# Transformer layer: cross-attention, quantized attention, sparse attention, ternary feed-forward

A Trainium2 kernel in raw Bass, and a series of changes to it. Each change is traced through the code, then its result is given.

The kernel runs token projections with attention, then a cross-attention block with hand-placed semaphores, an output projection, a sparse pairwise attention and a feed-forward layer with ternary weights. Many matmul operands are split into a rounded `hi` part and a `lo` remainder, so ScalarE, GpSimd or VectorE writes `hi`, another pass subtracts, and PE accumulates the products in PSUM. In the other stages `Line` gives each compute engine one counting semaphore: `did` increments it and returns a mark, and `need` makes an engine wait for a mark, skipping `None` and waits it has already made. The Trainium skill's page "TensorE: Matmul & The Clock Gate" states that matmuls start and complete in program order, so a PE mark covers all earlier PE matmuls. Tiles opened on an inner `ExitStack` give their bytes back when it closes, and marks or barriers must order whatever is written there next.

## The inputs

The reference program's inputs, by name, type and shape:

~~~text
x: float32 [8, 64, 512]
ctx_2048: float32 [8, 1601, 512]
L0_xattn_ln_w: float32 [512]
L0_xattn_ln_b: float32 [512]
L0_xattn_wq: float32 [2048, 512]
L0_xattn_wq_scale: float32 []
L0_xattn_q_in_scale: float32 [512]
L0_xattn_wqx: float32 [2048, 512]
L0_xattn_wqx_scale: float32 []
L0_xattn_qx_in_scale: float32 [512]
L0_xattn_wk: float32 [1024, 512]
L0_xattn_wk_scale: float32 []
L0_xattn_k_in_scale: float32 [512]
L0_xattn_wv: float32 [1024, 512]
L0_xattn_wv_scale: float32 []
L0_xattn_v_in_scale: float32 [512]
L0_xattn_w_kv_x: float32 [2048, 512]
L0_xattn_qln_w: float32 [128]
L0_xattn_qln_b: float32 [128]
L0_xattn_kln_w: float32 [128]
L0_xattn_kln_b: float32 [128]
L0_xattn_qxln_w: float32 [128]
L0_xattn_qxln_b: float32 [128]
L0_xattn_kxln_w: float32 [128]
L0_xattn_kxln_b: float32 [128]
L0_xattn_wproj: float32 [512, 4096]
L0_xattn_proj_w_scale: float32 []
L0_xattn_proj_in_scale: float32 []
L0_xattn_proj_smooth: float32 [4096]
L0_attn_gamma: float32 [512]
L0_attn_beta: float32 [512]
L0_attn_W1: float32 [128, 512]
L0_attn_b1: float32 [128]
L0_attn_W2: float32 [64, 128]
L0_attn_b2: float32 [64]
L0_attn_W3: float32 [1, 64]
L0_attn_b3: float32 [1]
L0_attn_Wqkv: float32 [192, 512]
L0_attn_bqkv: float32 [192]
L0_attn_Wout: float32 [512, 64]
L0_attn_bout: float32 [512]
L0_ffn_w1: float32 [2048, 512]
L0_ffn_b1: float32 [2048]
L0_ffn_w2: float32 [512, 2048]
L0_ffn_b2: float32 [512]
~~~

## The kernel

This version passes the check below. Parts that the changes do not touch are left out, as marked.

~~~python
from contextlib import ExitStack
import concourse.bass as bass
from concourse import mybir
P = 128
F32 = mybir.dt.float32
F32R = mybir.dt.float32r
BF16 = mybir.dt.bfloat16
FP8 = mybir.dt.float8e4
ALU = mybir.AluOpType
ACT = mybir.ActivationFunctionType
AX = mybir.AxisListType
EPS = 1e-5
SCALE = float(P) ** -0.5
ds = bass.ds
def cross_attention(nc, sems, ctx_t, ctx_n, q_dram, row_dram, wk_dram, wv_dram, rstd_dram, out_dram, ident_dram):
    B, SK, E = ctx_n.shape
    KP = ctx_t.shape[3]
    G = q_dram.shape[1]
    C = E // P
    NT = -(-SK // P)
    LAST = SK - (NT - 1) * P
    NG = -(-NT // 4)
    THIRD = KP // 3
    CH = [(0, 402), (402, 400), (802, 400), (1202, 400)]
    T0 = 3 * C
    PIECES = T0 + NT
    RING = 5
    assert KP % 6 == 0 and KP == CH[-1][0] + CH[-1][1] and PIECES % RING == 0 and G % 2 == 0
    NSTEP = B * G
    PE, DVE, ACT_, POOL, SP = nc.tensor, nc.vector, nc.scalar, nc.gpsimd, nc.sync
    with ExitStack() as stack:
        def sb(name, shape, dt=F32):
            return stack.enter_context(nc.sbuf_tensor(name, shape, dt))
        def ps(name, shape):
            return stack.enter_context(nc.psum_tensor(name, shape, F32))
        def sem(name):
            return sems.enter_context(nc.semaphore(name))
# ... lines 38 to 82 left out
        u_ps = ps("u_ps", [P, 512])
        s_const = sem("s_const")
        s_ident = sem("s_ident")
        s_stage = [sem(f"s_stage{r}") for r in range(RING)]
        s_hi = {ACT_: sem("s_hi_act"), DVE: sem("s_hi_dve")}
        s_lo = {POOL: sem("s_lo_pool"), DVE: sem("s_lo_dve")}
        s_wkin, s_wvin = sem("s_wkin"), sem("s_wvin")
        s_qin = [sem("s_qin0"), sem("s_qin1")]
        s_wkh, s_wk = sem("s_wkh"), sem("s_wk")
        s_wvh, s_wv = sem("s_wvh"), sem("s_wv")
        s_qh, s_q = sem("s_qh"), sem("s_q")
        s_kx = sem("s_kx")
        s_kxh, s_kxl = sem("s_kxh"), sem("s_kxl")
# ... lines 96 to 101 left out
        s_exp, s_inv = sem("s_exp"), sem("s_inv")
        s_t, s_pth, s_ptl = sem("s_t"), sem("s_pth"), sem("s_ptl")
        s_u, s_ue = sem("s_u"), sem("s_ue")
        s_utr, s_uth, s_utl = sem("s_utr"), sem("s_uth"), sem("s_utl")
        s_o, s_oe = sem("s_o"), sem("s_oe")
        s_out = [sem("s_out0"), sem("s_out1")]
        s_carry = {SP: sem("s_carry_sp"), POOL: sem("s_carry_pool"), DVE: sem("s_carry_dve")}
        def wait(eng, s, value):
            if not (isinstance(value, int) and value <= 0):
                eng.wait_ge(s, value)
                if not isinstance(value, int) and eng in (SP, POOL):
                    eng.sem_inc(s_carry[eng], 1)
        def hi_engine(k):
            return ACT_
        def lo_engine(k):
            return DVE
        def upto(engine_of, eng, k):
            return sum(engine_of(i) is eng for i in range(k + 1))
        def wait_split(eng, b, k):
            for who, s in s_lo.items():
                wait(eng, s, b * upto(lo_engine, who, PIECES - 1) + upto(lo_engine, who, k))
        def load_piece(b, k):
            bb, kk = (b, k - RING) if k >= RING else (b - 1, k - RING + PIECES)
            who = lo_engine(kk)
            wait(SP, s_lo[who], bb * upto(lo_engine, who, PIECES - 1) + upto(lo_engine, who, kk))
            if k < T0:
                third, c = divmod(k, C)
                src, dst = ctx_t[b, c, :, third * THIRD:(third + 1) * THIRD], stage[:, k % RING, :]
            else:
                t = k - T0
                rows = P if t < NT - 1 else LAST
                src, dst = ctx_n[b, t * P:t * P + rows, :], stage[0:rows, k % RING, 0:E]
            SP.dma_start(dst, src).then_inc(s_stage[k % RING], 16)
        def load_wk(n, g):
            wait(SP, s_wk, n)
            SP.dma_start(wk_raw[:], wk_dram[:, g, :, :]).then_inc(s_wkin, 16)
# ... lines 138 to 140 left out
        def load_q(n, b, g):
            wait(SP, s_q, n - 1)
            wait(SP, s_bias, n - 1)
            SP.dma_start(q_raw[:, g % 2, 0:P], q_dram[b, g, :, :]).then_inc(s_qin[g % 2], 16)
            SP.dma_start(q_raw[:, g % 2, P:P + 1], row_dram[b, g, :].rearrange("(r a) -> r a", a=1)).then_inc(s_qin[g % 2], 16)
        def split_piece(b, k):
            he, le = hi_engine(k), lo_engine(k)
            wait(he, s_stage[k % RING], 16 * (b * (PIECES // RING) + k // RING + 1))
            if k < T0:
                third, c = divmod(k, C)
                cols = slice(third * THIRD, (third + 1) * THIRD)
                users = [j for j in range(4) if CH[j][0] < cols.stop]
                wait(he, s_kx, b * G * 4 - (3 - users[-1]))
                src, hi, lo = stage[:, k % RING, :], ctxT_hi[:, c, cols], ctxT_lo[:, c, cols]
            else:
                t = k - T0
                rows = P if t < NT - 1 else LAST
                wait(he, s_u, b * G * NG - (NG - 1 - t // 4))
                src = stage[0:rows, k % RING, 0:E]
                hi, lo = ctxN_hi[0:rows, t, :], ctxN_lo[0:rows, t, :]
            if he is ACT_:
                ins = ACT_.activation(hi, src, ACT.Copy)
            else:
                ins = DVE.tensor_copy(hi, src)
            ins.then_inc(s_hi[he], 1)
            wait(le, s_hi[he], b * upto(hi_engine, he, PIECES - 1) + upto(hi_engine, he, k))
            le.tensor_tensor(lo, src, hi.bitcast(F32), ALU.subtract).then_inc(s_lo[le], 1)
        def split_wk(n, g):
            wait(POOL, s_wkin, 16 * (n + 1))
            wait(POOL, s_kx, 4 * (n - 1))
            POOL.tensor_scalar(wk_hi[:, g % 2, :, :], wk_raw[:], 1.0, None, ALU.mult).then_inc(s_wkh, 1)
            wait(POOL, s_wkh, n + 1)
            POOL.tensor_tensor(wk_lo[:, g % 2, :, :], wk_raw[:], wk_hi[:, g % 2, :, :].bitcast(F32),
                               ALU.subtract).then_inc(s_wk, 1)
        def split_wv(n):
            wait(POOL, s_wvin, 16 * (n + 1))
            wait(POOL, s_o, n)
            POOL.tensor_copy(wv_hi[:], wv_raw[:]).then_inc(s_wvh, 1)
            wait(POOL, s_wvh, n + 1)
            POOL.tensor_tensor(wv_lo[:], wv_raw[:], wv_hi[:].bitcast(F32), ALU.subtract).then_inc(s_wv, 1)
        def split_q(n, b, g):
            nth = b * (G // 2) + g // 2 + 1
            wait(POOL, s_qin[g % 2], 32 * nth)
            wait(POOL, s_sc, 4 * n)
            q = q_raw[:, g % 2, 0:P]
            POOL.tensor_copy(q_hi[:], q).then_inc(s_qh, 1)
            wait(POOL, s_qh, n + 1)
            POOL.tensor_tensor(q_lo[:], q, q_hi[:].bitcast(F32), ALU.subtract).then_inc(s_q, 1)
        def keys(n, b, g, j):
            c0, w = CH[j]
# ... lines 191 to 198 left out
            for i in range(C):
                for m, (lhs, rhs) in enumerate(((wk_hi, ctxT_hi), (wk_hi, ctxT_lo), (wk_lo, ctxT_hi))):
                    mm = PE.matmul(out, lhs[:, g % 2, i, :], rhs[:, i, c0:c0 + w],
                                   start=(i == 0 and m == 0), stop=(i == C - 1 and m == 2))
            mm.then_inc(s_kx, 1)
            wait(ACT_, s_kx, c + 1)
            if j == 0:
                wait(ACT_, s_sc, 4 * (n - 1))
            khi = kx_hi[:, g % 2, c0:c0 + w]
            ACT_.activation(khi, out, ACT.Copy).then_inc(s_kxh, 1)
            wait(ACT_, s_sql, c - 1)
            ACT_.activation(sq[:, c_par(j), 0:w], out, ACT.Square).then_inc(s_sq, 1)
            wait(DVE, s_sq, c + 1)
            DVE.tensor_tensor(kx_lo[:, g % 2, c0:c0 + w], out, khi.bitcast(F32),
                              ALU.subtract).then_inc(s_kxl, 1)
            wait(DVE, s_ssq, c - 1)
            DVE.tensor_copy(sq_hi[:, c_par(j), 0:w], sq[:, c_par(j), 0:w]).then_inc(s_sqh, 1)
            wait(DVE, s_sqh, c + 1)
            DVE.tensor_tensor(sq_lo[:, c_par(j), 0:w], sq[:, c_par(j), 0:w],
                              sq_hi[:, c_par(j), 0:w].bitcast(F32), ALU.subtract).then_inc(s_sql, 1)
        def c_par(j):
            return j % 2
        def key_squares(n, j):
# ... lines 222 to 226 left out
            PE.matmul(ssq_ps[:, 0:w], ones_r[:], sq_lo[:, c_par(j), 0:w],
                      start=False, stop=True).then_inc(s_ssq, 1)
            wait(ACT_, s_ssq, c + 1)
            if j == 0:
                wait(ACT_, s_col, 16 * n)
            ACT_.activation(ssq_row[0:1, c0:c0 + w], ssq_ps[0:1, 0:w], ACT.Copy,
                            scale=1.0 / P).then_inc(s_ssqe, 1)
        def key_rstd(n, b, g):
            wait(ACT_, s_ssqe, 4 * (n + 1))
            wait(ACT_, s_var, n)
            ACT_.dma_start(ssq_col[:], ssq_row[0:1, :]).then_inc(s_col, 16)
            wait(POOL, s_col, 16 * (n + 1))
            wait(POOL, s_pow, n)
            POOL.tensor_scalar(var_col[:], ssq_col[:], EPS, None, ALU.add).then_inc(s_var, 1)
            wait(POOL, s_var, n + 1)
            wait(POOL, s_rst, 16 * n)
            POOL.tensor_tensor(rstd_col[:], var_col[:], minus_half[:], ALU.pow).then_inc(s_pow, 1)
            wait(POOL, s_pow, n + 1)
            POOL.dma_start(rstd_dram[b, g, :].rearrange("(p t) -> p t", p=P), rstd_col[:]).then_inc(s_rst, 16)
        def spread_rstd(n, b, g):
            wait(SP, s_rst, 16 * (n + 1))
            wait(SP, s_ttr, 4 * n)
            SP.dma_start(rstd_bc[:], rstd_dram[b, g, 0:KP].partition_broadcast(P)).then_inc(s_bc, 16)
        def scores(n, g, j):
# ... lines 251 to 261 left out
            if j == 0:
                wait(DVE, s_bc, 16 * (n + 1))
                wait(DVE, s_t, NG * n)
            wait(DVE, s_sc, c + 1)
            DVE.sem_inc(s_carry[DVE], 1)
            DVE.tensor_tensor_reduce(prob[:, c0:c0 + v], sc_ps[:, c_par(j), 0:v], rstd_bc[:, c0:c0 + v],
                                     1.0, -3.0e38, ALU.mult, ALU.max, chunk_max[:, j:j + 1]).then_inc(s_ttr, 1)
        def softmax_bias(n, g):
            row_term = q_raw[:, g % 2, P:P + 1]
# ... lines 271 to 273 left out
            wait(DVE, s_max, n + 1)
            DVE.tensor_scalar(neg_bias[:], row_max[:], row_term, -SCALE, ALU.add, ALU.mult).then_inc(s_neg, 1)
            wait(DVE, s_neg, n + 1)
            wait(DVE, s_exp, n)
            DVE.scalar_tensor_tensor(exp_bias[:], row_term, SCALE, neg_bias[:], ALU.mult,
                                     ALU.add).then_inc(s_bias, 1)
        def exponentials(n):
            wait(ACT_, s_bias, n + 1)
            wait(ACT_, s_inv, n)
            ACT_.activation(prob[:, 0:SK], prob[:, 0:SK], ACT.Exp, bias=exp_bias[:, 0:1], scale=SCALE,
                            accum_out=row_sum[:]).then_inc(s_exp, 1)
        def tiles(t):
            return range(4 * t, min(4 * t + 4, NT))
        def prob_t(n, t):
# ... lines 288 to 301 left out
            hi, lo = pt_hi[0:rows, t % 2, 0:cols], pt_lo[0:rows, t % 2, 0:cols]
            wait(ACT_, s_t, d + 1)
            wait(ACT_, s_u, d - 1)
            ACT_.activation(hi, src, ACT.Copy).then_inc(s_pth, 1)
            wait(DVE, s_pth, d + 1)
            DVE.tensor_tensor(lo, src, hi.bitcast(F32), ALU.subtract).then_inc(s_ptl, 1)
        def values(n, b, g, t):
            d = NG * n + t
# ... lines 310 to 314 left out
            for k, y in enumerate(tiles(t)):
                w = P if y < NT - 1 else LAST
                for m, (lhs, rhs) in enumerate(((pt_hi, ctxN_hi), (pt_hi, ctxN_lo), (pt_lo, ctxN_hi))):
                    mm = PE.matmul(u_ps[:], lhs[0:w, t % 2, k * P:(k + 1) * P], rhs[0:w, y, :],
                                   start=(y == 0 and m == 0), stop=(y == NT - 1 and m == 2))
            mm.then_inc(s_u, 1)
        def value_norm(n):
            wait(DVE, s_exp, n + 1)
            wait(DVE, s_ue, n)
            DVE.reciprocal(inv_sum[:], row_sum[:]).then_inc(s_inv, 1)
            wait(ACT_, s_inv, n + 1)
            wait(ACT_, s_u, NG * (n + 1))
            wait(ACT_, s_utr, n)
            ACT_.activation(u_sb[:], u_ps[:], ACT.Copy, scale=inv_sum[:, 0:1]).then_inc(s_ue, 1)
        def value_t(n):
            wait(PE, s_ue, n + 1)
            wait(PE, s_ptl, NG * n + 3)
            for i in range(C):
                mm = PE.transpose(t_ps[:, 0, i * P:(i + 1) * P], u_sb[:, i * P:(i + 1) * P], ident[:])
            mm.then_inc(s_utr, 1)
            src = t_ps[:, 0, :].rearrange("p (i r) -> p i r", i=C)
            wait(ACT_, s_utr, n + 1)
            wait(ACT_, s_o, n)
            ACT_.activation(ut_hi[:], src, ACT.Copy).then_inc(s_uth, 1)
            wait(DVE, s_uth, n + 1)
            DVE.tensor_tensor(ut_lo[:], src, ut_hi[:].bitcast(F32), ALU.subtract).then_inc(s_utl, 1)
        def output(n, b, g):
            wait(PE, s_utl, n + 1)
            wait(PE, s_wv, n + 1)
            wait(PE, s_ptl, NG * n + 4)
            for i in range(C):
                for m, (lhs, rhs) in enumerate(((wv_hi, ut_hi), (wv_hi, ut_lo), (wv_lo, ut_hi))):
                    mm = PE.matmul(t_ps[:, 1, 0:P], lhs[:, i, :], rhs[:, i, :],
                                   start=(i == 0 and m == 0), stop=(i == C - 1 and m == 2))
            mm.then_inc(s_o, 1)
            wait(DVE, s_o, n + 1)
            wait(DVE, s_out[g % 2], 16 * (b * (G // 2) + g // 2))
            DVE.tensor_copy(o_sb[:, g % 2, :], t_ps[:, 1, 0:P]).then_inc(s_oe, 1)
            wait(SP, s_oe, n + 1)
            S = P // 2
            dst = out_dram[16 + 2 * g:18 + 2 * g, :, :].rearrange("h d s -> d h s")[:, :, ds(b * S, S)]
            SP.dma_start(dst, o_sb[:, g % 2, :].rearrange("d (h s) -> d h s", h=2)).then_inc(s_out[g % 2], 16)
        def step(b, g, first=0, last=3):
# ... lines 358 to 374 left out
            left = list(left)
            def refill(place):
                for _ in range(min(at.get(place, 0), len(left))):
                    kk = left.pop(0)
# ... lines 379 to 453 left out
        for eng in (PE, ACT_, POOL):
            eng.wait_ge(s_const, 4)
        PE.wait_ge(s_ident, 16)
        load_wk(0, 0)
# ... lines 458 to 474 left out
class Line:
    def __init__(self, nc, stack, n_dma=32):
        self.of = {e: stack.enter_context(nc.semaphore(f"line_{n}")) for n, e in
                   (("pe", nc.tensor), ("dve", nc.vector), ("act", nc.scalar), ("pool", nc.gpsimd))}
        self.count = {e: 0 for e in self.of}
        self.dma_sems = [stack.enter_context(nc.semaphore(f"line_dma{i}")) for i in range(n_dma)]
        self.dma_count = [0] * n_dma
        self.n_dma = 0
        self.met = {}
    def did(self, eng, ins):
        self.count[eng] += 1
        ins.then_inc(self.of[eng], 1)
        return self.of[eng], self.count[eng]
    def need(self, eng, *marks):
        for mark in marks:
            if mark is None:
                continue
            s, v = mark
            if self.met.get((eng, s), 0) < v:
                eng.wait_ge(s, v)
                self.met[eng, s] = v
    def dma(self, queue, out, in_, *marks):
# ... lines 497 to 505 left out
    def drain(self, *queues):
        for q in queues:
            for s, n in zip(self.dma_sems, self.dma_count):
                if n:
                    self.need(q, (s, 16 * n))
COLS = {}
N_COLS = 0
# ... lines 513 to 518 left out
ROWS = {}
N_ROWS = 0
# ... lines 521 to 524 left out
class Tokens:
    def __init__(self, nc, line, stack, dram, tag):
        self.nc, self.line, self.dram = nc, line, dram
        sb = lambda name, shape, dt=F32: stack.enter_context(nc.sbuf_tensor(f"{name}_{tag}", shape, dt))
# ... lines 529 to 536 left out
    def col(self, name, i=0):
        a = COLS[name][0] + i
        return self.cols[:, a:a + 1]
    def row(self, name):
        a, b = ROWS[name]
        return self.rows[:, a:b]
    def layernorm(self, pool, src, dst, mark):
        nc, line = self.nc, self.line
        stats, mv, ve, rstd = pool
        V, G = nc.vector, nc.gpsimd
        line.need(V, mark)
        for t in range(4):
            m = line.did(V, V.bn_stats(stats[:, t, :], src[:, t, :]))
            line.need(V, m)
            m = line.did(V, V.bn_aggr(mv[:, t, :], stats[:, t, :]))
        line.need(G, m)
        m = line.did(G, G.tensor_scalar(ve[:], mv[:, :, 1], EPS, None, ALU.add))
        line.need(G, m)
        m = line.did(G, G.tensor_tensor(rstd[:], ve[:], self.minus_half[:], ALU.pow))
        line.need(V, m)
        for t in range(4):
            m = line.did(V, V.tensor_scalar(dst[:, t, :], src[:, t, :], mv[:, t, 0:1], rstd[:, t:t + 1],
                                            ALU.subtract, ALU.mult))
        return m
    def norm_pool(self, stack, tag):
        sb = lambda name, shape: stack.enter_context(self.nc.sbuf_tensor(f"{name}_{tag}", shape, F32))
        return sb("stats", [P, 4, 6]), sb("mv", [P, 4, 2]), sb("ve", [P, 4]), sb("rstd", [P, 4])
    def to_features(self, src, dst, banks, mark, scale=None, shift=None):
        nc, line = self.nc, self.line
        line.need(nc.tensor, mark, *self.const)
        line.need(nc.scalar, *self.const)
        free = [None] * len(banks)
        for c in range(4):
            bank = banks[c % len(banks)]
            line.need(nc.tensor, free[c % len(banks)])
            for t in range(4):
                ins = nc.tensor.transpose(bank[:, t * P:(t + 1) * P], src[:, t, c * P:(c + 1) * P], self.ident[:])
            m = line.did(nc.tensor, ins)
            line.need(nc.scalar, m)
            if scale is None:
                ins = nc.scalar.activation(dst[:, c, :], bank[:], ACT.Copy)
            else:
                ins = nc.scalar.activation(dst[:, c, :], bank[:], ACT.Identity,
                                           scale=self.col(scale, c), bias=self.col(shift, c))
            m = free[c % len(banks)] = line.did(nc.scalar, ins)
        return m
    def quantize_steps(self, tmp, src, recip, dst, dst_free, *marks):
        nc, line = self.nc, self.line
        V, A = nc.vector, nc.scalar
# ... lines 586 to 605 left out
    def quant_tmp(self, stack, tag):
        sb = lambda name, dt: stack.enter_context(self.nc.sbuf_tensor(f"{name}_{tag}", [P, 4, 512], dt))
        return (sb("t1", F32), sb("t2", BF16), sb("c2", BF16), sb("a8", FP8), sb("h8", FP8), sb("g8", FP8),
                sb("d", BF16))
def project_tokens(nc, line, tk):
    dram = tk.dram
    PE, V, A, G, SP = nc.tensor, nc.vector, nc.scalar, nc.gpsimd, nc.sync
    need, did, dma = line.need, line.did, line.dma
    with ExitStack() as stack:
        sb = lambda name, shape, dt=F32: stack.enter_context(nc.sbuf_tensor(name, shape, dt))
        ps = lambda name, shape: stack.enter_context(nc.psum_tensor(name, shape, F32))
# ... lines 617 to 626 left out
        with ExitStack() as inner:
            x_sb = inner.enter_context(nc.sbuf_tensor("x_a", [P, 4, 512], F32))
            x1 = inner.enter_context(nc.sbuf_tensor("x1_a", [P, 4, 512], F32))
# ... lines 630 to 637 left out
            for i, s in enumerate(("wq_scale", "wqx_scale", "wk_scale", "wv_scale")):
                m_sc = did(V, V.tensor_scalar(w_sc[:, 4 * i:4 * i + 4], tk.cols[:, a + 4 * i:a + 4 * i + 4],
                                              tk.row(s), None, ALU.mult))
            need(V, m_sc, m_ln)
            need(A, m_sc)
            need(G, m_sc)
        tmp = tk.quant_tmp(stack, "a")
        w_raw = sb("w_raw", [P, 2, 4, 512])
        w_hi = sb("w_hi", [P, 2, 4, 512], F32R)
        w_lo = sb("w_lo", [P, 2, 4, 512], F32R)
        stats = sb("stats_h", [P, 4, 4, 6])
# ... lines 649 to 675 left out
        def quantize(n):
# ... lines 677 to 680 left out
            quant_of[sc] = None
            for m in tk.quantize_steps(tmp, lnT, recip[:, 4 * sc:4 * sc + 4], xq[:, slot, :, :], xq_free[slot]):
                quant_of[sc] = (slot, m)
                yield m
        def weights_high(n, c):
            r, sc = n % 2, blocks[n][1]
            e = G if c == 3 else A
            scale = w_sc[:, 4 * sc + c:4 * sc + c + 1]
            need(e, landed[n], used_w[r])
            if e is G:
                ins = G.tensor_scalar(w_hi[:, r, c, :], w_raw[:, r, c, :], scale, None, ALU.mult)
            else:
                ins = A.activation(w_hi[:, r, c, :], w_raw[:, r, c, :], ACT.Copy, scale=scale)
            split[n, c] = did(e, ins)
        def weights_low(n, c):
            r, sc = n % 2, blocks[n][1]
            need(V, landed[n], used_w[r], split[n, c])
            split[n] = used_raw[r] = did(V, V.scalar_tensor_tensor(
                w_lo[:, r, c, :], w_raw[:, r, c, :], w_sc[:, 4 * sc + c:4 * sc + c + 1],
                w_hi[:, r, c, :].bitcast(F32), ALU.mult, ALU.subtract))
            if c == 3 and n + 2 < len(blocks):
                load_block(n + 2)
# ... lines 703 to 854 left out
        def less_maximum(i):
            u = i % 2
            s3 = mm_ps[:, u, :].rearrange("p (k j) -> p k j", j=64)
            need(V, s_ready[i], p_free[u])
            need(V, did(V, V.tensor_reduce(mx[:, u, :], s3, AX.X, ALU.max)))
            mm_free[u] = did(V, V.tensor_tensor(prob[:, u, :].rearrange("p (k j) -> p k j", j=64), s3,
                                                mx[:, u, :].unsqueeze(2).broadcast_to([P, 8, 64]), ALU.subtract))
# ... lines 862 to 872 left out
        def mix(i):
            t, gh = units[i]
            u = i % 2
            need(PE, p_ready[i], tr_free[u])
            for gi in range(4):
                ins = PE.transpose(tr_ps[:, u, gi * P:(gi + 1) * P], prob[:, u, gi * P:(gi + 1) * P], tk.ident[:])
            m = p_free[u] = did(PE, ins)
            need(A, m, pt_free[u])
            m = tr_free[u] = did(A, A.activation(probT[:, u, :], tr_ps[:, u, :], ACT.Copy))
            if i < 7:
                exponentials(i + 1)
            need(PE, m, mm_free[2], mm_free[3])
            for gi in range(4):
                g = 4 * gh + gi
                for b2 in range(2):
                    half_rows = slice(64 * b2, 64 * b2 + 64)
                    ins = PE.matmul(mm_ps[:, 2 + b2, gi * P:(gi + 1) * P],
                                    v_sb[half_rows, t, g * P:(g + 1) * P],
                                    probT[half_rows, u, gi * P:(gi + 1) * P], start=True, stop=True)
            m = pt_free[u] = did(PE, ins)
            for b2, e in enumerate((V, A)):
                need(e, m, o_free[b2])
                if e is V:
                    ins = V.tensor_copy(o_sb[:, b2, :], mm_ps[:, 2 + b2, :])
                else:
                    ins = A.activation(o_sb[:, b2, :], mm_ps[:, 2 + b2, :], ACT.Copy)
                m_o = mm_free[2 + b2] = did(e, ins)
                tok = slice(t * P + b2 * 64, t * P + b2 * 64 + 64)
                o_free[b2] = dma(SP, dram["cat"][8 * gh:8 * gh + 8, :, tok].rearrange("f d s -> d f s"),
                                 o_sb[:, b2, :].rearrange("d (f s) -> d f s", s=64), m_o)
# ... lines 903 to 910 left out
                less_maximum(i + 1)
            mix(i)
        line.drain(SP)
def project_out(nc, line, tk, x2):
    dram = tk.dram
    PE, V, A, G, SP = nc.tensor, nc.vector, nc.scalar, nc.gpsimd, nc.sync
    need, did, dma = line.need, line.did, line.dma
    with ExitStack() as stack:
        sb = lambda name, shape, dt=F32: stack.enter_context(nc.sbuf_tensor(name, shape, dt))
        acc = stack.enter_context(nc.psum_tensor("acc_ps", [P, 4, 512], F32))
# ... lines 921 to 937 left out
        def load_weights(n, *marks):
            w_in[n] = dma(SP, w_raw[:, n % 2, :, :],
                          dram["wprojT"][512 * n:512 * n + 512, :].rearrange("(f d) o -> d f o", d=P), *marks)
# ... lines 941 to 951 left out
        for n in range(8):
# ... lines 953 to 959 left out
            *_, m_q = steps[n]
            if n + 2 < 8:
                load_weights(n + 2, m_w)
            need(PE, m_q, m_w)
            for t in range(4):
                for f in range(4):
                    for part in (w_hi, w_lo):
                        ins = PE.matmul(acc[:, t, :], catq[:, r, f, t * P:(t + 1) * P], part[:, r, f, :],
                                        start=(n == 0 and f == 0 and part is w_hi),
                                        stop=(n == 7 and f == 3 and part is w_lo))
            free[r] = did(PE, ins)
        need(V, free[1], m_x, m_p)
        for t in range(4):
            m = did(V, V.scalar_tensor_tensor(x2[:, t, :], acc[:, t, :], psc[:, 0:1], x_sb[:, t, :], ALU.mult, ALU.add))
        line.drain(SP)
        return m
def sparse_attention(nc, line, tk, x2, x3, w1_place, landed, mark):
    dram = tk.dram
    PE, V, A, G, SP = nc.tensor, nc.vector, nc.scalar, nc.gpsimd, nc.sync
    need, did, dma = line.need, line.did, line.dma
    BIG = 3.0e38
    TOPK = 6
    with ExitStack() as stack:
        sb = lambda name, shape, dt=F32: stack.enter_context(nc.sbuf_tensor(name, shape, dt))
        ps = lambda name, shape: stack.enter_context(nc.psum_tensor(name, shape, F32))
# ... lines 985 to 1032 left out
        for c in range(4):
            ins = PE.matmul(s_ps[:, 2, :], wk2[:, c, :, :].rearrange("p h e -> p (h e)"), yT[:, c, :],
                            start=(c == 0), stop=(c == 3))
        m_k = did(PE, ins)
        with ExitStack() as inner:
            vx_in = inner.enter_context(nc.sbuf_tensor("y2_d", [P, 4, 8, 2, 64], F32))
            for h in range(2):
                m_y2 = did(V, V.tensor_copy(vx_in[:, :, :, h, :], yT[:].rearrange("p c (b s) -> p c b s", b=8)))
            need(PE, m_y2)
            for b in range(8):
                for c in range(4):
                    ins = PE.matmul(v_ps[:, b * 64:(b + 1) * 64], vx_in[:, c, b, :, :].rearrange("p h s -> p (h s)"),
                                    wv[:, c, :], start=(c == 0), stop=(c == 3))
            m_v = did(PE, ins)
        for e in (V, A, G):
            need(e, m_v)
        need(A, m_h)
        did(A, A.activation(hT[:], s_ps[:, 0, :], ACT.Copy))
        m_h = did(A, A.activation(hTb[:], s_ps[:, 0, :], ACT.Identity, bias=tk.col("b1")))
        m_z = did(G, G.memset(qbd[:], 0.0))
        m_w3 = did(G, G.memset(w3b[:], 0.0))
        need(A, m_z, m_q, m_k, m_w3)
        for b2 in range(2):
            hr = slice(64 * b2, 64 * b2 + 64)
            did(A, A.activation(qbd[hr, :, b2, :], s_ps[hr, 1, :].rearrange("p (k h s) -> p k h s", h=2, s=64)[:, :, b2, :],
                                ACT.Identity, bias=tk.col("bq")[hr, :]))
            did(A, A.activation(k2[hr, :, :], s_ps[hr, 2, :].rearrange("p (k h s) -> p k h s", h=2, s=64)[:, :, b2, :],
                                ACT.Identity, bias=tk.col("bk")[hr, :]))
            m_qk = did(A, A.activation(w3b[hr, b2:b2 + 1], tk.col("w3")[hr, :], ACT.Copy))
        need(V, m_v)
        need(V, did(V, V.tensor_tensor(v2[:], v_ps[:].rearrange("p (b e) -> p b e", b=8),
                                       tk.row("bv").unsqueeze(1).broadcast_to([P, 8, 64]), ALU.add)))
        m_vb = did(V, V.tensor_tensor(vblk[:].rearrange("p b (k x) -> p (b k) x", x=4),
                                      v2[:].rearrange("p b (k x) -> p (b k) x", x=4),
                                      halfmask[:].unsqueeze(1).broadcast_to([P, P, 4]), ALU.mult))
        sim2 = sb("sim2", [P, 4, 72])
        kblk = sb("kblk", [P, 2, 32, 64])
        kb_free, kb_ready = [None] * 2, {}
        need(G, m_qk)
        def spread_keys(k):
            need(G, kb_free[k % 2])
            kb_ready[k] = did(G, G.tensor_tensor(
                kblk[:, k % 2, :, :], k2[:, k, :].unsqueeze(1).broadcast_to([P, 32, 64]),
                blockmask[:].unsqueeze(2).broadcast_to([P, 32, 64]), ALU.mult))
        m_i = did(G, G.memset(sim2[:], -BIG))
        moved = []
        with ExitStack() as inner:
            isb = lambda name, shape: inner.enter_context(nc.sbuf_tensor(name, shape, F32))
            pair1 = isb("pair1", [P, 4, 64, 64])
            pair2 = isb("pair2", [P, 4, 512])
            simx = isb("simx", [2, 2, 1024])
            below = yT[:].rearrange("p c s -> p (c s)")
            m_w1 = m_y2
            p1_free, p2_free, b_free, row_free = [None] * 4, [None] * 4, [None] * 2, [None] * 2
            p1_ready, p2_ready, sx_free = {}, {}, [(), ()]
            need(V, m_h)
            need(G, m_h)
            need(PE, m_qk, m_vb)
            def last_layer(m):
                k, ch = divmod(m, 8)
                bank = (sim_ps, v_ps)[m % 2]
                need(PE, p2_ready[m], row_free[m % 2])
                mark = p2_free[m % 4] = did(PE, PE.matmul(bank[0:2, :], w3b[:], pair2[:, m % 4, :], start=True, stop=True))
                r, h = m // 2 % 2, m % 2
                need(A, mark, *(sx_free[r] if h == 0 else ()))
                mark = row_free[m % 2] = did(A, A.activation(simx[:, r, 512 * h:512 * h + 512], bank[0:2, :],
                                                             ACT.Identity, bias=tk.row("b3")[0:2, :]))
                if h == 1:
                    i0 = 8 * (ch - 1)
                    sx_free[r] = [dma(SP, sim2[64 * b2 + i0:64 * b2 + i0 + 16, k, 0:64],
                                      simx[b2:b2 + 1, r, :].rearrange("o (i j) -> o i j", j=64), mark, m_i)
                                  for b2 in range(2)]
                    moved.extend(sx_free[r])
            def first_layer(k, q):
                i0 = 16 * q
                for b2, eng in enumerate((V, G)):
                    b, r = 2 * k + b2, (2 * k + b2) % 4
                    need(eng, p1_free[r])
                    hb, hh = hTb[:, b * 64 + i0:b * 64 + i0 + 16], hT[:, b * 64:(b + 1) * 64]
                    part = pair1[:, r, i0:i0 + 16, :]
                    m = did(eng, eng.tensor_tensor(part, hb.unsqueeze(2).broadcast_to([P, 16, 64]),
                                                   hh.unsqueeze(1).broadcast_to([P, 16, 64]), ALU.subtract))
                    need(A, m)
                    p1_ready[k, q] = did(A, A.activation(part, part, ACT.Relu))
            for q in range(4):
                first_layer(0, q)
            for k in range(4):
                for ch in range(8):
                    item = 8 * k + ch
                    need(PE, b_free[ch % 2], p1_ready[k, ch // 2])
# ... lines 1123 to 1133 left out
                    if ch < 4 and k < 3:
                        first_layer(k + 1, ch)
                    if ch == 5:
                        m_w1 = ternary_quarter(nc, line, w1_place, k, below[:], thr, m_thr, m_w1)
                p1_free[(2 * k) % 4] = p1_free[(2 * k + 1) % 4] = m
            last_layer(31)
            spread_keys(0)
# ... lines 1141 to 1162 left out
        inv = sb("inv_d", [P, 32])
        ao = sb("ao_d", [P, 4, 64])
        aoT = sb("aoT_d", [64, 512])
        need(V, m_qk)
        pr_free, pr_ready = [None] * 2, [None] * 2
        ao_free, s_free, sc_free, pt_free, b_free = None, None, None, None, [None] * 2
        def weigh(k):
            nonlocal s_free, sc_free
            r = k % 2
            need(PE, kb_ready[k], s_free)
            for i in range(4):
                ins = PE.matmul(s_ps[:, i, :], qbd[:, k, :, :].rearrange("p b s -> p (b s)"),
                                kblk[:, r, 8 * i:8 * i + 8, :].rearrange("p h s -> p (h s)"), start=True, stop=True)
            m = kb_free[r] = did(PE, ins)
            if k < 2:
                spread_keys(k + 2)
            need(V, m, sc_free)
            s3 = s_ps[:].rearrange("p i (h j) -> p (i h) j", j=64)
            m = s_free = did(V, V.scalar_tensor_tensor(sc[:], s3, 2.0 ** -0.5,
                                                       mask[:, k, :].unsqueeze(1).broadcast_to([P, 32, 64]),
                                                       ALU.mult, ALU.add))
            need(V, m)
            need(V, did(V, V.tensor_reduce(mx[:], sc[:], AX.X, ALU.max)))
            need(V, pr_free[r])
            m = did(V, V.tensor_tensor(prob[:, r, :, :], sc[:], mx[:].unsqueeze(2).broadcast_to([P, 32, 64]),
                                       ALU.subtract))
            sc_free = m
# ... lines 1190 to 1251 left out
def ternary_place(nc, stack, name, shape):
    with nc.sbuf_tensor(f"{name}_raw", shape, F32) as raw:
        pass
    w = stack.enter_context(nc.sbuf_tensor(name, shape, F32R))
    return raw, w
def load_ternary(line, queue, dram_w, raw, *marks):
    src = dram_w.rearrange("(c p) o -> p c o", p=P)
    n = src.shape[1] // 4
    return [line.dma(queue, raw[:, i * n:i * n + n, :], src[:, i * n:i * n + n, :], *marks)
            for i in range(4)]
def abs_sums(nc, line, raw, landed, junk, sums):
    A = nc.scalar
    flat = raw[:].rearrange("p c o -> p (c o)")
    for i in range(4):
        line.need(A, landed[i])
        m = line.did(A, A.activation(junk[:], flat[:, 2048 * i:2048 * i + 2048], ACT.Abs, accum_out=sums[:, i:i + 1]))
        line.need(A, m)
    return m
def ternary_threshold(nc, line, sums, ones, bank, thr, *marks):
    PE, V = nc.tensor, nc.vector
    need, did = line.need, line.did
    need(V, *marks)
    m = did(V, V.tensor_reduce(sums[:, 4:5], sums[:, 0:4], AX.X, ALU.add))
    need(PE, m)
    m = did(PE, PE.matmul(bank, ones[:], sums[:, 4:5], start=True, stop=True))
    need(V, m)
    need(V, did(V, V.tensor_scalar(thr[:, 0:1], bank, 1.0 / (512 * 2048), 0.7, ALU.mult, ALU.mult)))
    return did(V, V.tensor_scalar(thr[:, 1:2], thr[:, 0:1], -1.0, None, ALU.mult))
def ternary_quarter(nc, line, place, i, below, thr, *marks, on=None):
    V, G = nc.vector, on or nc.gpsimd
    raw, part = (x[:].rearrange("p c o -> p (c o)")[:, 2048 * i:2048 * i + 2048] for x in place)
    line.need(G, *marks)
    line.need(V, *marks)
    m = line.did(G, G.tensor_scalar(below[:], raw, thr[:, 1:2], None, ALU.is_le))
    line.need(V, m)
    return line.did(V, V.scalar_tensor_tensor(part, raw, thr[:, 0:1], below[:], ALU.is_ge, ALU.subtract))
def ternary_ffn(nc, line, tk, x3, w1t, m_w1, mark):
    dram = tk.dram
    PE, V, A, G, SP = nc.tensor, nc.vector, nc.scalar, nc.gpsimd, nc.sync
    need, did, dma = line.need, line.did, line.dma
    RING = 3
    with ExitStack() as stack:
        sb = lambda name, shape, dt=F32: stack.enter_context(nc.sbuf_tensor(name, shape, dt))
        ps = lambda name, shape: stack.enter_context(nc.psum_tensor(name, shape, F32))
# ... lines 1296 to 1310 left out
        h_hi = sb("hhi_e", [P, RING, 512], F32R)
        h_lo = sb("hlo_e", [P, RING, 512], F32R)
        pool = tk.norm_pool(stack, "e")
        landed = load_ternary(line, SP, dram["ffn_w2T"], place[0])
        m_1 = did(G, G.memset(ones[:], 1.0))
        m = tk.layernorm(pool, x3, xn, mark)
        m = tk.to_features(xn, xT, [h_ps[:, 0, :], h_ps[:, 1, :]], m)
        need(V, m)
        need(PE, m)
        m = did(V, V.tensor_copy(x_hi[:], xT[:]))
        need(V, m)
        m_x = did(V, V.tensor_tensor(x_lo[:], xT[:], x_hi[:].bitcast(F32), ALU.subtract))
        m_sums = abs_sums(nc, line, place[0], landed, junk, sums)
        need(PE, m_1)
        m_thr = ternary_threshold(nc, line, sums, ones, m_ps[:, 0:1], thr, m_sums)
        need(PE, m_w1, m_x)
        hs_ready, hs_free, hp_free, w_ready, w_below = {}, [None] * RING, [None] * RING, {}, {}
        def hidden(f):
            r = f % RING
            need(PE, hs_free[r])
            for c in range(4):
                for part in (x_hi, x_lo):
                    ins = PE.matmul(h_ps[:, r, :], w1t[:, c, f * P:(f + 1) * P], part[:, c, :],
                                    start=(c == 0 and part is x_hi), stop=(c == 3 and part is x_lo))
            m = did(PE, ins)
            need(A, m, hs_free[r])
            m = did(A, A.activation(h[:, r, :], h_ps[:, r, :], ACT.Gelu, bias=tk.col("ffn_b1", f)))
            need(V, m, hp_free[r])
            m = did(V, V.tensor_copy(h_hi[:, r, :], h[:, r, :]))
            need(V, m)
            hs_ready[f] = hs_free[r] = did(V, V.tensor_tensor(h_lo[:, r, :], h[:, r, :], h_hi[:, r, :].bitcast(F32),
                                                              ALU.subtract))
        def output(f):
            r = f % RING
            need(PE, hs_ready[f], w_ready[f // 4])
            for t in range(4):
                for part in (h_hi, h_lo):
                    ins = PE.matmul(o_ps[:, t, :], part[:, r, t * P:(t + 1) * P], w2t[:, f, :],
                                    start=(f == 0 and part is h_hi), stop=(f == 15 and part is h_lo))
            hp_free[r] = did(PE, ins)
        w_ready[0] = ternary_quarter(nc, line, place, 0, below[:, 0, :], thr, m_thr, on=V)
        hidden(0)
        hidden(1)
        for f in range(16):
            if f % 4 == 0 and f < 12:
                q = f // 4 + 1
                w_ready[q] = ternary_quarter(nc, line, place, q, below[:, q % 2, :], thr, m_thr, w_ready.get(q - 2))
            if f + 2 < 16:
                hidden(f + 2)
            output(f)
        need(G, m_x)
        m1 = did(G, G.tensor_tensor(xn[:], x3[:], tk.row("ffn_b2").unsqueeze(1).broadcast_to([P, 4, 512]), ALU.add))
        need(V, hp_free[15 % RING], m1)
        for t in range(4):
# ... lines 1365 to 1367 left out
def build(nc, dram):
    with ExitStack() as stack:
# ... lines 1370 to 1377 left out
        with ExitStack() as keep:
# ... lines 1379 to 1381 left out
            x2 = keep.enter_context(nc.sbuf_tensor("x2", [P, 4, 512], F32))
            x3 = keep.enter_context(nc.sbuf_tensor("x3", [P, 4, 512], F32))
            w1_place = ternary_place(nc, keep, "w1t", [P, 4, 2048])
            landed = load_ternary(line, nc.scalar, dram["ffn_w1T"], w1_place[0])
            m = project_out(nc, line, tk, x2)
            nc.all_engine_barrier()
            m, m_w1 = sparse_attention(nc, line, tk, x2, x3, w1_place, landed, m)
            nc.all_engine_barrier()
            ternary_ffn(nc, line, tk, x3, w1_place[1], m_w1, m)
def kernel(**inputs):
    import numpy as np
# ... lines 1393 to 1395 left out
    X, T = "L0_xattn_", "L0_attn_"
    def column(v):
        return v.reshape(-1, P).T
# ... lines 1399 to 1413 left out
    B, SK, E = ctx.shape
    KP = 1602
# ... lines 1416 to 1436 left out
    for name, v in arrays.items():
        v = ins[f"in_{name}"] = np.ascontiguousarray(v)
        dram[name] = nc.dram_tensor(f"in_{name}", v.shape, F32, kind="ExternalInput").ap()
    for name, shape in (("q_cross", (B, 8, P, P)), ("row_cross", (B, 8, P)), ("wk_c", (P, 8, 4, P)),
                        ("rstd", (B, 8, 13 * P)), ("cat", (32, P, 512))):
        dram[name] = nc.dram_tensor(f"scratch_{name}", shape, F32, kind="Internal").ap()
    dram["out"] = nc.dram_tensor("out_dram", (B * 64, E), F32, kind="ExternalOutput").ap()
# ... lines 1444 to 1447 left out
~~~

## The check

Each version is built for the chip and then run in the instruction-level simulator with its race detector on. The run must end, and the outputs must be finite and agree with the reference within bounds. A version can fail by a data race (a PSUM bank conflict among them), a semaphore race, a deadlock, NaN or inf, wrong values, a read of memory that it has not written, or a refusal by the build. The simulator fills memory that was never written with NaN and refuses most reads of bytes that still belong to an earlier tile.

## Change 1, to the kernel above

This one passes the check and is taken as given; some later changes start from it.

~~~diff
--- before.py
+++ after.py
@@ -911,7 +911,7 @@
                 less_maximum(i + 1)
             mix(i)
         line.drain(SP)
-def project_out(nc, line, tk, x2):
+def project_out(nc, line, tk, x2, w1_raw):
     dram = tk.dram
     PE, V, A, G, SP = nc.tensor, nc.vector, nc.scalar, nc.gpsimd, nc.sync
     need, did, dma = line.need, line.did, line.dma
@@ -960,6 +960,8 @@
             *_, m_q = steps[n]
             if n + 2 < 8:
                 load_weights(n + 2, m_w)
+            if n == 2:
+                landed = load_ternary(line, SP, dram["ffn_w1T"], w1_raw)
             need(PE, m_q, m_w)
             for t in range(4):
                 for f in range(4):
@@ -972,7 +974,7 @@
         for t in range(4):
             m = did(V, V.scalar_tensor_tensor(x2[:, t, :], acc[:, t, :], psc[:, 0:1], x_sb[:, t, :], ALU.mult, ALU.add))
         line.drain(SP)
-        return m
+        return m, landed
 def sparse_attention(nc, line, tk, x2, x3, w1_place, landed, mark):
     dram = tk.dram
     PE, V, A, G, SP = nc.tensor, nc.vector, nc.scalar, nc.gpsimd, nc.sync
@@ -1034,18 +1036,15 @@
             ins = PE.matmul(s_ps[:, 2, :], wk2[:, c, :, :].rearrange("p h e -> p (h e)"), yT[:, c, :],
                             start=(c == 0), stop=(c == 3))
         m_k = did(PE, ins)
-        with ExitStack() as inner:
-            vx_in = inner.enter_context(nc.sbuf_tensor("y2_d", [P, 4, 8, 2, 64], F32))
-            for h in range(2):
-                m_y2 = did(V, V.tensor_copy(vx_in[:, :, :, h, :], yT[:].rearrange("p c (b s) -> p c b s", b=8)))
-            need(PE, m_y2)
-            for b in range(8):
-                for c in range(4):
-                    ins = PE.matmul(v_ps[:, b * 64:(b + 1) * 64], vx_in[:, c, b, :, :].rearrange("p h s -> p (h s)"),
-                                    wv[:, c, :], start=(c == 0), stop=(c == 3))
-            m_v = did(PE, ins)
-        for e in (V, A, G):
-            need(e, m_v)
+        vx_in = sb("y2_d", [P, 4, 8, 2, 64])
+        for h in range(2):
+            m_y2 = did(V, V.tensor_copy(vx_in[:, :, :, h, :], yT[:].rearrange("p c (b s) -> p c b s", b=8)))
+        need(PE, m_y2)
+        for b in range(8):
+            for c in range(4):
+                ins = PE.matmul(v_ps[:, b * 64:(b + 1) * 64], vx_in[:, c, b, :, :].rearrange("p h s -> p (h s)"),
+                                wv[:, c, :], start=(c == 0), stop=(c == 3))
+        m_v = did(PE, ins)
         need(A, m_h)
         did(A, A.activation(hT[:], s_ps[:, 0, :], ACT.Copy))
         m_h = did(A, A.activation(hTb[:], s_ps[:, 0, :], ACT.Identity, bias=tk.col("b1")))
@@ -1080,7 +1079,7 @@
             isb = lambda name, shape: inner.enter_context(nc.sbuf_tensor(name, shape, F32))
             pair1 = isb("pair1", [P, 4, 64, 64])
             pair2 = isb("pair2", [P, 4, 512])
-            simx = isb("simx", [2, 2, 1024])
+            simx = y[0:2, :, :].rearrange("p (r c) s -> p r (c s)", r=2)
             below = yT[:].rearrange("p c s -> p (c s)")
             m_w1 = m_y2
             p1_free, p2_free, b_free, row_free = [None] * 4, [None] * 4, [None] * 2, [None] * 2
@@ -1314,13 +1313,13 @@
         landed = load_ternary(line, SP, dram["ffn_w2T"], place[0])
         m_1 = did(G, G.memset(ones[:], 1.0))
         m = tk.layernorm(pool, x3, xn, mark)
+        m_sums = abs_sums(nc, line, place[0], landed, junk, sums)
         m = tk.to_features(xn, xT, [h_ps[:, 0, :], h_ps[:, 1, :]], m)
         need(V, m)
         need(PE, m)
         m = did(V, V.tensor_copy(x_hi[:], xT[:]))
         need(V, m)
         m_x = did(V, V.tensor_tensor(x_lo[:], xT[:], x_hi[:].bitcast(F32), ALU.subtract))
-        m_sums = abs_sums(nc, line, place[0], landed, junk, sums)
         need(PE, m_1)
         m_thr = ternary_threshold(nc, line, sums, ones, m_ps[:, 0:1], thr, m_sums)
         need(PE, m_w1, m_x)
@@ -1382,8 +1381,7 @@
             x2 = keep.enter_context(nc.sbuf_tensor("x2", [P, 4, 512], F32))
             x3 = keep.enter_context(nc.sbuf_tensor("x3", [P, 4, 512], F32))
             w1_place = ternary_place(nc, keep, "w1t", [P, 4, 2048])
-            landed = load_ternary(line, nc.scalar, dram["ffn_w1T"], w1_place[0])
-            m = project_out(nc, line, tk, x2)
+            m, landed = project_out(nc, line, tk, x2, w1_place[0])
             nc.all_engine_barrier()
             m, m_w1 = sparse_attention(nc, line, tk, x2, x3, w1_place, landed, m)
             nc.all_engine_barrier()
~~~

## Change 2, on top of change 1

~~~diff
--- before.py
+++ after.py
@@ -1058,18 +1058,11 @@
             did(A, A.activation(k2[hr, :, :], s_ps[hr, 2, :].rearrange("p (k h s) -> p k h s", h=2, s=64)[:, :, b2, :],
                                 ACT.Identity, bias=tk.col("bk")[hr, :]))
             m_qk = did(A, A.activation(w3b[hr, b2:b2 + 1], tk.col("w3")[hr, :], ACT.Copy))
-        need(V, m_v)
-        need(V, did(V, V.tensor_tensor(v2[:], v_ps[:].rearrange("p (b e) -> p b e", b=8),
-                                       tk.row("bv").unsqueeze(1).broadcast_to([P, 8, 64]), ALU.add)))
-        m_vb = did(V, V.tensor_tensor(vblk[:].rearrange("p b (k x) -> p (b k) x", x=4),
-                                      v2[:].rearrange("p b (k x) -> p (b k) x", x=4),
-                                      halfmask[:].unsqueeze(1).broadcast_to([P, P, 4]), ALU.mult))
         sim2 = sb("sim2", [P, 4, 72])
         kblk = sb("kblk", [P, 2, 32, 64])
         kb_free, kb_ready = [None] * 2, {}
-        need(G, m_qk)
         def spread_keys(k):
-            need(G, kb_free[k % 2])
+            need(G, m_qk, kb_free[k % 2])
             kb_ready[k] = did(G, G.tensor_tensor(
                 kblk[:, k % 2, :, :], k2[:, k, :].unsqueeze(1).broadcast_to([P, 32, 64]),
                 blockmask[:].unsqueeze(2).broadcast_to([P, 32, 64]), ALU.mult))
@@ -1086,7 +1079,6 @@
             p1_ready, p2_ready, sx_free = {}, {}, [(), ()]
             need(V, m_h)
             need(G, m_h)
-            need(PE, m_qk, m_vb)
             def last_layer(m):
                 k, ch = divmod(m, 8)
                 bank = (sim_ps, v_ps)[m % 2]
@@ -1115,6 +1107,13 @@
                     p1_ready[k, q] = did(A, A.activation(part, part, ACT.Relu))
             for q in range(4):
                 first_layer(0, q)
+            need(V, m_v)
+            need(V, did(V, V.tensor_tensor(v2[:], v_ps[:].rearrange("p (b e) -> p b e", b=8),
+                                           tk.row("bv").unsqueeze(1).broadcast_to([P, 8, 64]), ALU.add)))
+            m_vb = did(V, V.tensor_tensor(vblk[:].rearrange("p b (k x) -> p (b k) x", x=4),
+                                          v2[:].rearrange("p b (k x) -> p (b k) x", x=4),
+                                          halfmask[:].unsqueeze(1).broadcast_to([P, P, 4]), ALU.mult))
+            need(PE, m_qk, m_vb)
             for k in range(4):
                 for ch in range(8):
                     item = 8 * k + ch
@@ -1133,7 +1132,7 @@
                     if ch < 4 and k < 3:
                         first_layer(k + 1, ch)
                     if ch == 5:
-                        m_w1 = ternary_quarter(nc, line, w1_place, k, below[:], thr, m_thr, m_w1)
+                        m_w1 = ternary_quarter(nc, line, w1_place, k, below[:], thr, m_thr, m_w1, m_k)
                 p1_free[(2 * k) % 4] = p1_free[(2 * k + 1) % 4] = m
             last_layer(31)
             spread_keys(0)
~~~

The change computes `v2` and `vblk` after the first `first_layer` calls, moves the GpSimd wait on `m_qk` into `spread_keys`, and passes `m_k` to `ternary_quarter`. Two things are to be checked: whether all PE reads of `yT` are ordered before GpSimd writes `below` there, and whether VectorE's read of `v_ps` is ordered before `last_layer` has PE write that bank.

The four matmuls into `s_ps[:, 2, :]` read `yT` and end in `m_k`; the PE group after them reads `vx_in` and `wv`. GpSimd's write of `below`, which is `yT`, is preceded in `ternary_quarter` by `line.need(G, *marks)`, and the marks are now `m_thr`, `m_w1` and `m_k`. Matmuls complete in program order, so the count at `m_k` covers every earlier PE read of `yT`. The first `m_w1` is `m_y2`, which covers VectorE's copies. GpSimd's other use of `m_qk`, reading `k2`, has its wait inside `spread_keys`.

VectorE reads `v_ps` in the add that fills `v2`, after `need(V, m_v)`. The product into `vblk` waits for that add and gives `m_vb`. `need(PE, m_qk, m_vb)` stands directly after it and directly before `for k in range(4)`. The four `first_layer(0, q)` calls ahead of it run on VectorE, GpSimd and ScalarE. `last_layer` is only defined earlier, so its matmuls into `v_ps`, for odd `m`, are issued behind that wait.

Verdict: it passes the check.

Result: the version passed the check.

## Change 3, on top of change 2

~~~diff
--- before.py
+++ after.py
@@ -1132,7 +1132,7 @@
                     if ch < 4 and k < 3:
                         first_layer(k + 1, ch)
                     if ch == 5:
-                        m_w1 = ternary_quarter(nc, line, w1_place, k, below[:], thr, m_thr, m_w1, m_k)
+                        m_w1 = ternary_quarter(nc, line, w1_place, k, below[:], thr, m_thr, m_w1)
                 p1_free[(2 * k) % 4] = p1_free[(2 * k + 1) % 4] = m
             last_layer(31)
             spread_keys(0)
@@ -1312,13 +1312,13 @@
         landed = load_ternary(line, SP, dram["ffn_w2T"], place[0])
         m_1 = did(G, G.memset(ones[:], 1.0))
         m = tk.layernorm(pool, x3, xn, mark)
-        m_sums = abs_sums(nc, line, place[0], landed, junk, sums)
         m = tk.to_features(xn, xT, [h_ps[:, 0, :], h_ps[:, 1, :]], m)
         need(V, m)
         need(PE, m)
         m = did(V, V.tensor_copy(x_hi[:], xT[:]))
         need(V, m)
         m_x = did(V, V.tensor_tensor(x_lo[:], xT[:], x_hi[:].bitcast(F32), ALU.subtract))
+        m_sums = abs_sums(nc, line, place[0], landed, junk, sums)
         need(PE, m_1)
         m_thr = ternary_threshold(nc, line, sums, ones, m_ps[:, 0:1], thr, m_sums)
         need(PE, m_w1, m_x)
~~~

The change drops `m_k` from the marks passed to `ternary_quarter` in `sparse_attention` and moves `abs_sums` after the `x_lo` subtraction in `ternary_ffn`. Two things are to be checked: whether PE's reads of `yT` up to `m_k` are ordered before GpSimd's first write of `below` into it, and whether `m_sums` still orders all four `sums` columns before `ternary_threshold` reads them.

In the version it starts from, GpSimd's wait on `m_qk` sits inside `spread_keys`, and `spread_keys(0)` comes after the loop. At `k = 0`, `ch == 5`, GpSimd runs `line.need(G, *marks)` with `m_thr`, from a threshold computed in the lines left out ahead of the `s_ps[:, 2, :]` group, and `m_w1`, which is `m_y2`. `m_y2` marks VectorE's copies of `yT`, issued without a `need` on `m_k`. GpSimd's `m_h` is the `hTb` activation, which ScalarE issues before `need(A, m_z, m_q, m_k, m_w3)`. `m_vb` goes to PE, and `first_layer` makes ScalarE wait for GpSimd, while each `p1_free` that GpSimd has been given up to here is still `None`.

So PE can still be reading `yT[:, c, :]` for `s_ps[:, 2, :]` when GpSimd passes its marks and `G.tensor_scalar(below[:], ...)` overwrites all 2048 columns of `yT`. This write after read has no wait between its two sides: a data race on `yT`.

In `abs_sums` each of four activations is followed by `line.need(A, m)`, and the fourth mark is `m_sums`. `need(V, *marks)` precedes the reduction of `sums[:, 0:4]`, so that place holds.

Verdict: it fails with a data race.

Result: the version failed with a data race.

~~~text
RaceCondition: Single-core race (core 0)
WRITE(yT_d) without proper synchronization with prior op READ(yT_d) which is PE instruction #9722, but this WRITE is only synchronized with PE instructions through #9717.
Prior Instruction I-12799 :  PE Matmult out=[dt.float32@s_ps_d_set+1024:[[2048, 128], [1, 512]]] in=[dt.float32@yT_d_set:[[2048, 128], [1, 512]], dt.float32@wk2_d_set:[[512, 128], [1, 128]]] start_tensor_calc=True stop_tensor_calc=False tile_size=(128, 128) tile_position=(0, 0) 
[cut]
~~~

## Change 4, on top of change 1

~~~diff
--- before.py
+++ after.py
@@ -1162,13 +1162,17 @@
         inv = sb("inv_d", [P, 32])
         ao = sb("ao_d", [P, 4, 64])
         aoT = sb("aoT_d", [64, 512])
+        need(G, m_qk)
         need(V, m_qk)
-        pr_free, pr_ready = [None] * 2, [None] * 2
+        kb_free, pr_free, pr_ready = [None] * 2, [None] * 2, [None] * 2
         ao_free, s_free, sc_free, pt_free, b_free = None, None, None, None, [None] * 2
         def weigh(k):
             nonlocal s_free, sc_free
             r = k % 2
-            need(PE, kb_ready[k], s_free)
+            need(G, kb_free[r])
+            m = did(G, G.tensor_tensor(kblk[:, r, :, :], k2[:, k, :].unsqueeze(1).broadcast_to([P, 32, 64]),
+                                       blockmask[:].unsqueeze(2).broadcast_to([P, 32, 64]), ALU.mult))
+            need(PE, m, s_free)
             for i in range(4):
                 ins = PE.matmul(s_ps[:, i, :], qbd[:, k, :, :].rearrange("p b s -> p (b s)"),
                                 kblk[:, r, 8 * i:8 * i + 8, :].rearrange("p h s -> p (h s)"), start=True, stop=True)
@@ -1313,13 +1317,13 @@
         landed = load_ternary(line, SP, dram["ffn_w2T"], place[0])
         m_1 = did(G, G.memset(ones[:], 1.0))
         m = tk.layernorm(pool, x3, xn, mark)
-        m_sums = abs_sums(nc, line, place[0], landed, junk, sums)
         m = tk.to_features(xn, xT, [h_ps[:, 0, :], h_ps[:, 1, :]], m)
         need(V, m)
         need(PE, m)
         m = did(V, V.tensor_copy(x_hi[:], xT[:]))
         need(V, m)
         m_x = did(V, V.tensor_tensor(x_lo[:], xT[:], x_hi[:].bitcast(F32), ALU.subtract))
+        m_sums = abs_sums(nc, line, place[0], landed, junk, sums)
         need(PE, m_1)
         m_thr = ternary_threshold(nc, line, sums, ones, m_ps[:, 0:1], thr, m_sums)
         need(PE, m_w1, m_x)
~~~

The change makes `weigh` build its `kblk` slot on GpSimd, recreates `kb_free` before it, and moves `abs_sums` later in `ternary_ffn`. Two things are to be checked: whether the writes of one `kblk` slot by `weigh` and by `spread_keys` are ordered against each other by waits, and whether PE's matmuls in `weigh(k)` read only the finished block for that `k`.

`spread_keys(0)`, after `last_layer(31)`, has GpSimd multiply `k2[:, 0, :]` by `blockmask` into slot 0 of `kblk`. `weigh(0)` has `r = 0` and now issues the same multiply into the same slot. In front of it stands `need(G, kb_free[r])`, but `kb_free` was just rebound to `[None] * 2`, and `need` skips `None`. `need(G, m_qk)` names a ScalarE mark older than both writes. `weigh` no longer uses the first write's mark, `kb_ready[0]`. The Trainium skill's page "GPSIMD Engine Reference" says consecutive Pool instructions are no barrier between cores, and the two writes of slot 0 have no wait between them: a data race on `kblk`. `weigh(3)` repeats it with `spread_keys(3)`, but `weigh(0)` comes first.

Both writes carry the same products, and each core serves the same 16 partitions in both, so a chip's bytes would not change; the race detector's rule is broken.

PE waits for `m`, the later write, and `spread_keys(k + 2)` waits for `kb_free[r] = did(PE, ins)`. PE's matmuls therefore read the finished block.

Verdict: it fails with a data race.

Result: the version failed with a data race.

~~~text
RaceCondition: Single-core race (core 0)
WRITE(kblk) without proper synchronization with prior op WRITE(kblk) which is Pool instruction #717, but this WRITE is only synchronized with Pool instructions through #716.
Prior Instruction I-13356 :  PL TensorTensor out=[dt.float32@kblk_set:[[4096, 128], [1, 2048]]] in=[dt.float32@k2_set:[[256, 128], [0, 32], [1, 64]], dt.float32@blockmask_set:[[32, 128], [1, 32], [0, 64]]] op=AluOpType.mult  update:S[line_pool]++1
Current Instruction I-13443 :  PL TensorTensor wait:S[line_dma19]>=64 out=[dt.float32@kblk_set:[[4096, 128], [1, 2048]]] in=[dt.float32@k2_set:[[256, 128], [0, 32], [1, 64]], dt.float32@blockmask_set:[[32, 128], [1, 32], [0, 64]]] op=AluOpType.mult  update:S[line_pool]++1
~~~

## Change 5, to the kernel above

~~~diff
--- before.py
+++ after.py
@@ -640,7 +640,6 @@
                                               tk.row(s), None, ALU.mult))
             need(V, m_sc, m_ln)
             need(A, m_sc)
-            need(G, m_sc)
         tmp = tk.quant_tmp(stack, "a")
         w_raw = sb("w_raw", [P, 2, 4, 512])
         w_hi = sb("w_hi", [P, 2, 4, 512], F32R)
~~~

The change removes GpSimd's wait on `m_sc` after the weight scales are computed in `project_tokens`. Two things are to be checked: whether GpSimd's read of `w_sc` in `weights_high` is ordered after VectorE's write of it by some remaining wait, and whether GpSimd's writes to tiles that reuse the memory of `x_a` and `x1_a` are ordered after the last accesses there.

VectorE writes `w_sc` in four `tensor_scalar` instructions of four columns each, the last giving `m_sc`. VectorE and ScalarE still wait for it through `need(V, m_sc, m_ln)` and `need(A, m_sc)`. In `weights_high`, `e = G if c == 3 else A` sends column 3 of every block to GpSimd, which reads `w_sc[:, 4 * sc + 3:4 * sc + 4]` as `scale`. Its remaining wait is `need(e, landed[n], used_w[r])`: `landed[n]` is the arrival of `w_raw`, and `used_w[r]` guards the reuse of a `w_hi` slot. Neither counts VectorE's writes of `w_sc`.

GpSimd can therefore reach its first `c == 3` multiply as soon as the block has landed, before VectorE has filled that column. The scale operand then lies in bytes of `w_sc` that hold nothing, and the read is refused.

As to reused memory, `w_hi` is opened after `inner` closes, but behind `tmp` and `w_raw`, so GpSimd's store there does not reach the bytes of `x_a` and `x1_a`. So the unwritten `w_sc` is met first.

Verdict: it reads memory that it has not written, or goes out of bounds.

Result: the version read memory that it had not written, or went out of bounds.

~~~text
RuntimeError: Attempt to read data for sbuf tensor w_sc (id: 16) accessed memory that's uninitialized
~~~

## Change 6, to the kernel above

~~~diff
--- before.py
+++ after.py
@@ -1348,13 +1348,13 @@
                     ins = PE.matmul(o_ps[:, t, :], part[:, r, t * P:(t + 1) * P], w2t[:, f, :],
                                     start=(f == 0 and part is h_hi), stop=(f == 15 and part is h_lo))
             hp_free[r] = did(PE, ins)
-        w_ready[0] = ternary_quarter(nc, line, place, 0, below[:, 0, :], thr, m_thr, on=V)
         hidden(0)
+        w_ready[0] = ternary_quarter(nc, line, place, 0, below[:, 0, :], thr, m_thr)
         hidden(1)
         for f in range(16):
             if f % 4 == 0 and f < 12:
                 q = f // 4 + 1
-                w_ready[q] = ternary_quarter(nc, line, place, q, below[:, q % 2, :], thr, m_thr, w_ready.get(q - 2))
+                w_ready[q] = ternary_quarter(nc, line, place, q, below[:, q % 2, :], thr, w_ready.get(q - 2))
             if f + 2 < 16:
                 hidden(f + 2)
             output(f)
~~~

The change computes the first `w2t` quarter's comparison on GpSimd after `hidden(0)` and omits `m_thr` from the later `ternary_quarter` calls. Two things are to be checked: whether GpSimd and VectorE are both already ordered after `m_thr` when quarters 1 to 3 read `thr`, and whether each `below` slot is rewritten only after VectorE has read its previous contents.

Quarter 0 now calls `ternary_quarter` with `m_thr` and without `on=V`. Inside, `line.need(G, *marks)` and `line.need(V, *marks)` put GpSimd and VectorE both behind `m_thr`, VectorE's write of `thr[:, 1:2]`. That write itself follows the write of `thr[:, 0:1]` through a `need`. Quarters 1 to 3 are issued later on the same two engines, at `f = 0`, `4` and `8`, so their reads of `thr` stand behind waits already made. `m_thr` also follows `m_sums`, hence the landed `raw`.

`below` has slots 0, 1, 0, 1 for quarters 0 to 3. Quarter 1 gets `w_ready.get(-1)`, which is `None`, and is the first of these quarters in slot 1. Quarters 2 and 3 get `w_ready[0]` and `w_ready[1]`, VectorE's subtractions that read slots 0 and 1. GpSimd waits for them before its write, and VectorE waits for GpSimd's mark before each read.

`hidden(0)` uses no `w_ready`, so running it first closes no circle; `output(0)` still waits for `w_ready[0]`.

Verdict: it passes the check.

Result: the version passed the check.
